# A change to a kernel

A Trainium2 kernel in raw Bass for eight cores. Each change is traced through the code before it is run; then its result is given, and at the end why.

## The inputs

From the reference program:

~~~python
kernel_name = 'mk_prb_d1_jaxref_2048_3ae323'
def setup_inputs(seed: int = 0):
    np.random.seed(seed)
    _w = jnp.asarray
    def _L0_attn_setup():
        import jax, jax.numpy as jnp
        import numpy as np
        import math
        HIDDEN = 2048
        NUM_HEADS = 16
        HEAD_SIZE = HIDDEN // NUM_HEADS
        BATCH = 2
        SEQ = 2048
        key = jax.random.key(seed)
        k_x, k_wq, k_bq, k_wo, k_bo = jax.random.split(key, 5)
        scale_in = 1.0 / math.sqrt(HIDDEN)
        return {'x': jax.random.normal(k_x, (BATCH, SEQ, HIDDEN), dtype=jnp.float32), 'Wqkv': jax.random.normal(k_wq, (HIDDEN, 3 * HIDDEN), dtype=jnp.float32) * scale_in, 'bqkv': jax.random.normal(k_bq, (3 * HIDDEN,), dtype=jnp.float32) * 0.01, 'Wo': jax.random.normal(k_wo, (HIDDEN, HIDDEN), dtype=jnp.float32) * scale_in, 'bo': jax.random.normal(k_bo, (HIDDEN,), dtype=jnp.float32) * 0.01}
    _L0_attn_in = _L0_attn_setup()
    def _L0_ffn_setup():
        import jax, jax.numpy as jnp
        import numpy as np
        QMAX = 127.0
        EPS = 1e-08
        def _quant_dequant(v, axis):
            scale = jnp.max(jnp.abs(v), axis=axis, keepdims=True) / QMAX
            scale = jnp.maximum(scale, EPS)
            q = jnp.clip(jnp.round(v / scale), -QMAX, QMAX)
            return q * scale
        def _ste(v, axis):
            return v + jax.lax.stop_gradient(_quant_dequant(v, axis) - v)
        key = jax.random.key(seed)
        k1, k2, k3 = jax.random.split(key, 3)
        H, I = (2048, 5632)
        x = jax.random.normal(k1, (4, 2048, H), dtype=jnp.float32)
        w_gate_up = jax.random.normal(k2, (2 * I, H), dtype=jnp.float32) * H ** (-0.5)
        w_down = jax.random.normal(k3, (H, I), dtype=jnp.float32) * I ** (-0.5)
        return {'x': x, 'w_gate_up': w_gate_up, 'w_down': w_down}
    _L0_ffn_in = _L0_ffn_setup()
    _d = {
        "L0_attn_x": _L0_attn_in["x"],
        "L0_attn_Wqkv": _L0_attn_in["Wqkv"],
        "L0_attn_bqkv": _L0_attn_in["bqkv"],
        "L0_attn_Wo": _L0_attn_in["Wo"],
        "L0_attn_bo": _L0_attn_in["bo"],
        "L0_ffn_w_gate_up": _L0_ffn_in["w_gate_up"],
        "L0_ffn_w_down": _L0_ffn_in["w_down"],
    }
    _x0 = _d["L0_attn_x"]
    _d["L0_attn_x"] = jax.random.normal(jax.random.fold_in(jax.random.key(seed), 1), (4, 4096, 2048), dtype=_x0.dtype)
    del _x0
    return _d
~~~

## The kernel

This version passes the check below. Parts that the changes do not touch are left out, as marked.

~~~python
import contextlib
import numpy as np
import ml_dtypes
import concourse.bass as bass
import concourse.mybir as mybir
from concourse.bass_utils import run_bass_kernel_spmd
F32 = mybir.dt.float32
F16 = mybir.dt.float16
BF16 = mybir.dt.bfloat16
AF = mybir.ActivationFunctionType
ALU = mybir.AluOpType
AX = mybir.AxisListType
B, S, D = 4, 4096, 2048
NH, HD = 16, 128
DFF = 5632
NCORE = 8
QSC = 1.0 / float(np.sqrt(128.0))
INV127 = float(np.float32(1.0 / 127.0))
EPS_LN = 1e-5
EPS_Q = 1e-8
NT = S // 128
OS = S // 2
ONT = OS // 128
NIC = DFF // 128
# ... lines 25 to 29 left out
RING = 6
NLEAD = RING * 8
NKQ = 16 * 8 + 16 * 4
NUNIT = NKQ + 4 * 32
NJOB = 16 + NR1
def proj_unit(u):
    if u < NLEAD:
        return u % RING, u // RING
    if u < 128:
        return RING + (u - NLEAD) // 8, (u - NLEAD) % 8
    if u < NKQ:
        return 16 + (u - 128) // 4, (u - 128) % 4
    return 32 + 4 * ((u - NKQ) // 32), (u - NKQ) % 32
def item_first(i):
    if i < RING:
        return i
    if i < 16:
        return NLEAD + 8 * (i - RING)
    if i < 32:
        return 128 + 4 * (i - 16)
    return NKQ + 32 * ((i - 32) // 4)
def item_end(i):
    if i < RING:
        return NLEAD - RING + i + 1
    if i < 16:
        return NLEAD + 8 * (i - RING + 1)
    if i < 32:
        return 128 + 4 * (i - 16 + 1)
    return NKQ + 32 * ((i - 32) // 4 + 1)
def proj_order():
    order = []
    u = 0
    for t in range(NT + 1):
        if t < NT:
            order.append(("ln", t))
        order += [("item", k) for k in {3: (0,), 4: (1, 2), 5: (3,), 6: (4, 5)}.get(t, ())]
        if t >= 1:
            order.append(("tr", t - 1))
            if t - 1 >= 3:
                n = (2, 1, 2, 1)[t % 4] if t < NT else NLEAD - u
                order += [("unit", u + i) for i in range(n)]
                u += n
    placed = RING
    turn = -1
    for u in range(NLEAD, NUNIT):
        while placed < 48 and u >= min(item_end(placed - RING) + 1, item_first(placed)):
            order.append(("item", placed))
            placed += 1
        order.append(("unit", u))
        while turn < NJOB and u >= NLEAD and (turn + 2) * (NUNIT - NLEAD) <= (u - NLEAD + 1) * (NJOB + 1):
            order.append(("turn", turn))
            turn += 1
    while turn < NJOB:
        order.append(("turn", turn))
        turn += 1
    return order
def stage_proj(nc, sem, T):
    const_ld = sem("const_ld")
    const_done = sem("const_done")
    x_ld = [sem(f"sa_xld{i}") for i in range(3)]
    bn_step = sem("sa_bn")
    stat_done = sem("sa_stat")
    sd_done = sem("sa_sd")
    rstd_done = sem("sa_rstd")
    coef_done = sem("sa_coef")
    norm_done = sem("sa_norm")
    tr_done = sem("sa_tr")
    tra_done = sem("sa_tra")
    trv_done = sem("sa_trv")
    w_ld = [sem(f"sa_wld{i}") for i in range(3)]
    w_cast = sem("sa_cast")
# ... lines 101 to 111 left out
    sx_st = sem("sa_sxst")
    order = proj_order()
    with contextlib.ExitStack() as es:
        def sb(name, shape, dt, **kw):
            return es.enter_context(nc.sbuf_tensor(name, shape, dt, **kw))
        xnT = sb("sa_xnT", [128, 16 * S], BF16)
        wst = [sb(f"sa_wst{i}", [128, 1024], F32) for i in range(3)]
        wqb = sb("sa_wqb", [128, RING * 2048], BF16)
        kq = [sb(f"sa_kq{i}", [128, 512], BF16) for i in range(4)]
        bvb = [sb(f"sa_bvb{i}", [128, 512], F32) for i in range(2)]
# ... lines 122 to 126 left out
        bn6 = sb("sa_bn6", [128, 2 * 24], F32)
        mv = sb("sa_mv", [128, 2 * NT], F32)
        sdv = sb("sa_sdv", [128, NT], F32)
        rstd = sb("sa_rstd_sb", [128, NT], F32)
        nmr = sb("sa_nmr", [128, NT], F32)
        am = sb("sa_am_sb", [128, NJOB], F32)
        rc = sb("sa_rc_sb", [128, NJOB], F32)
        ps = [es.enter_context(nc.psum_tensor(f"sa_ps{i}", [128, 512], F32))[:] for i in range(4)]
        pt2 = [es.enter_context(nc.psum_tensor(f"sa_pt{i}", [128, 1024], F32)) for i in range(2)]
# ... lines 136 to 138 left out
        def bank(u):
            return ps[u % 4] if u < NLEAD else ps[u % 8]
        def scale_of(j):
            return T.sx_all[:, j:j + 1] if j < 16 else T.s1_all[:, j - 16:j - 15]
        with nc.Block() as block:
            @block.sync
            def _(sync):
                for t in range(NT):
                    if t >= 3:
                        sync.wait_ge(norm_done, t - 2)
                    sync.dma_start(out=x3[t % 3], in_=T.x_in[t * 128:(t + 1) * 128, :]
                                   ).then_inc(x_ld[t % 3], 16)
                for j in range(NJOB):
                    if j < 2:
                        sync.wait_ge(norm_done, NT - 1 + j)
                    else:
                        sync.wait_ge(y_done, j - 1)
# ... lines 156 to 159 left out
            def _(gpsimd):
                def load_half(h):
                    gpsimd.dma_start(out=wst[h % 3][:],
                                     in_=T.wqkv[h // 2, :, (h % 2) * 1024:(h % 2 + 1) * 1024]
                                     ).then_inc(w_ld[h % 3], 16)
                for h in range(3):
                    load_half(h)
                for what, k in order:
                    if what == "item":
                        for h in (2 * k, 2 * k + 1):
                            if h + 3 < 96:
                                gpsimd.wait_ge(w_cast, h + 1)
                                load_half(h + 3)
                    elif what == "unit":
                        item, blk = proj_unit(k)
                        if k < NKQ:
                            gpsimd.wait_ge(kq_done, k + 1)
                            dst = T.kT_st if item < 16 else T.qT_st
                            n = item % 16
                            dst = dst[n * 128:(n + 1) * 128, blk * 512:(blk + 1) * 512]
                        else:
                            v = (item - 32) // 4
                            gpsimd.wait_ge(v_done, k - NKQ + 1)
                            dst = T.v_r[blk, :, 4 * v:4 * v + 4, :]
# ... lines 184 to 188 left out
                        gpsimd.dma_start(out=dst, in_=kq[k % 4][:]).then_inc(out_st[k % 4], 16)
                        if k in (NLEAD, NLEAD + 1):
                            v = k - NLEAD
                            gpsimd.dma_start(out=bvb[v][:],
                                             in_=bass.AP(T.bv_t, v * 512, [[0, 128], [1, 512]])
                                             ).then_inc(bv_ld[v], 16)
                    elif what == "turn" and k >= 0 and k < NJOB:
                        gpsimd.wait_ge(q_done, k + 1)
                        dst = (T.qx_st[k * 128:(k + 1) * 128, :] if k < 16
# ... lines 198 to 209 left out
            def _(tensor):
                tensor.wait_ge(const_ld, 16 * 3)
                for what, k in order:
                    if what == "tr":
                        tensor.wait_ge(norm_done, k + 1)
                        if k >= 2:
# ... lines 216 to 220 left out
                        mm.then_inc(tr_done, 1)
                    if what != "unit":
                        continue
                    u = k
                    item, blk = proj_unit(u)
                    first = u == item_first(item)
                    if not first:
                        tensor.wait_ge(w_cast, 2 * (item + (1 if u < NKQ else 4)))
                    if u < NLEAD and item == 0:
                        tensor.wait_ge(tra_done, 4 * (blk + 1))
                        tensor.wait_ge(trv_done, 4 * (blk + 1))
                    if 4 <= u < NLEAD + 4:
                        tensor.wait_ge(kq_done, u - 3)
                    elif u >= NLEAD + 8:
                        if u - 8 < NKQ:
                            tensor.wait_ge(kq_done, u - 7)
                        else:
                            tensor.wait_ge(v_done, u - 7 - NKQ)
                    for dc in range(16):
                        if first and u < NKQ and dc % 8 == 0:
                            tensor.wait_ge(w_cast, 2 * item + dc // 8 + 1)
                        if first and u >= NKQ and dc % 2 == 0:
                            tensor.wait_ge(w_cast, 2 * item + dc // 2 + 1)
                        if u < NKQ:
                            at = (item % RING) * 2048 + dc * 128
                            mm = tensor.matmul(bank(u), wqb[:, at:at + 128],
                                               xnT[:, dc * S + blk * 512: dc * S + (blk + 1) * 512],
                                               start=(dc == 0), stop=(dc == 15))
                        else:
                            at = ((item + dc // 4) % RING) * 2048 + (dc % 4) * 512
                            mm = tensor.matmul(bank(u),
                                               xnT[:, dc * S + blk * 128: dc * S + (blk + 1) * 128],
                                               wqb[:, at:at + 512],
                                               start=(dc == 0), stop=(dc == 15))
                    mm.then_inc(mm_done, 1)
            @block.scalar
            def _(scalar):
                scalar.dma_start(out=T.bq_sb[:], in_=T.bqkv2).then_inc(const_ld, 16)
                scalar.dma_start(out=T.ident[:], in_=T.ident_in).then_inc(const_ld, 16)
                scalar.dma_start(out=T.mk_sb[:], in_=T.masks_in).then_inc(const_ld, 16)
                scalar.wait_ge(const_done, 5)
                for what, k in order:
                    if what == "ln":
                        scalar.wait_ge(stat_done, k + 1)
                        scalar.activation(out=sdv[:, k:k + 1], in_=mv[:, 2 * k + 1:2 * k + 2],
                                          func=AF.Sqrt, bias=T.eps_c[:]).then_inc(sd_done, 1)
                        scalar.wait_ge(coef_done, k + 1)
                        if k >= 2:
                            scalar.wait_ge(tr_done, k - 1)
                        scalar.activation(out=xnb[k % 2][:], in_=x3[k % 3], func=AF.Identity,
                                          scale=rstd[:, k:k + 1], bias=nmr[:, k:k + 1]
                                          ).then_inc(norm_done, 1)
                    elif what == "tr":
                        scalar.wait_ge(tr_done, k + 1)
                        scalar.activation(out=xnT_r[:, 0:8, k * 128:(k + 1) * 128],
                                          in_=ptr[k % 2][:, 0:8, :], func=AF.Identity
                                          ).then_inc(tra_done, 1)
                    elif what == "unit" and k < NKQ:
                        item, blk = proj_unit(k)
                        col = 16 + item if item < 16 else item - 16
                        scalar.wait_ge(mm_done, k + 1)
                        if k >= 4:
                            scalar.wait_ge(out_st[k % 4], 16 * (k // 4))
                        scalar.activation(out=kq[k % 4][:], in_=bank(k), func=AF.Identity,
                                          scale=1.0 if item < 16 else QSC,
                                          bias=T.bqs_sb[:, col:col + 1]).then_inc(kq_done, 1)
                    elif what == "turn":
                        if 0 <= k < NJOB:
                            scalar.wait_ge(rc_done, k + 1)
                            if k >= 2:
                                scalar.wait_ge(q_done, k - 1)
                            scalar.activation(out=y16[k % 2], in_=xt[k % 2][:],
                                              func=AF.Identity, scale=rc[:, k:k + 1],
                                              bias=T.m16_c[:]).then_inc(y_done, 1)
                        if k + 1 < 16:
                            t = k + 1
                            scalar.wait_ge(x_ld[t % 2], 16 * (11 + t // 2 + 1))
                            scalar.activation(out=xt[t % 2][:], in_=xt[t % 2][:],
                                              func=AF.Identity, scale=rstd[:, t:t + 1],
                                              bias=nmr[:, t:t + 1]).then_inc(n_done, 1)
            @block.vector
            def _(vector):
                vector.memset(T.ones_f[:], 1.0).then_inc(const_done, 1)
                vector.memset(T.eps_c[:], EPS_LN).then_inc(const_done, 1)
                vector.memset(T.m16_c[:], MAGIC16).then_inc(const_done, 1)
                vector.wait_ge(const_ld, 16 * 3)
                vector.tensor_scalar(out=T.bqs_sb[:, 0:16], in0=T.bq_sb[:, 0:16], scalar1=QSC,
                                     scalar2=None, op0=ALU.mult).then_inc(const_done, 1)
                vector.tensor_copy(out=T.bqs_sb[:, 16:32], in_=T.bq_sb[:, 16:32]
                                   ).then_inc(const_done, 1)
                for what, k in order:
                    if what == "ln":
                        vector.wait_ge(x_ld[k % 3], 16 * (k // 3 + 1))
                        s6 = (k % 2) * 24
                        for c in range(4):
                            vector.bn_stats(out=bn6[:, s6 + 6 * c:s6 + 6 * c + 6],
                                            in_=x3[k % 3][:, c * 512:(c + 1) * 512]
                                            ).then_inc(bn_step, 1)
                        vector.wait_ge(bn_step, 4 * (k + 1))
                        vector.bn_aggr(out=mv[:, 2 * k:2 * k + 2], in_=bn6[:, s6:s6 + 24]
                                       ).then_inc(stat_done, 1)
                        vector.wait_ge(sd_done, k + 1)
                        vector.reciprocal(out=rstd[:, k:k + 1], in_=sdv[:, k:k + 1]
                                          ).then_inc(rstd_done, 1)
                        vector.wait_ge(rstd_done, k + 1)
                        vector.scalar_tensor_tensor(out=nmr[:, k:k + 1], in0=mv[:, 2 * k:2 * k + 1],
                                                    scalar=-1.0, in1=rstd[:, k:k + 1],
                                                    op0=ALU.mult, op1=ALU.mult
                                                    ).then_inc(coef_done, 1)
                    elif what == "tr":
                        vector.wait_ge(tr_done, k + 1)
                        vector.tensor_copy(out=xnT_r[:, 8:16, k * 128:(k + 1) * 128],
                                           in_=ptr[k % 2][:, 8:16, :]).then_inc(trv_done, 1)
                    elif what == "item":
                        if k >= RING:
                            vector.wait_ge(mm_done, item_end(k - RING))
                        for h in (2 * k, 2 * k + 1):
                            at = (k % RING) * 2048 + (h % 2) * 1024
                            vector.wait_ge(w_ld[h % 3], 16 * (h // 3 + 1))
                            vector.tensor_copy(out=wqb[:, at:at + 1024], in_=wst[h % 3][:]
                                               ).then_inc(w_cast, 1)
                    elif what == "unit" and k >= NKQ:
                        item, blk = proj_unit(k)
                        v = (item - 32) // 4
                        vector.wait_ge(bv_ld[v % 2], 16 * (v // 2 + 1))
                        vector.wait_ge(mm_done, k + 1)
                        vector.wait_ge(out_st[k % 4], 16 * (k // 4))
                        vector.tensor_add(out=kq[k % 4][:], in0=bank(k), in1=bvb[v % 2][:]
                                          ).then_inc(v_done, 1)
                    elif what == "turn":
                        j = k + 1
                        if j < NJOB:
# ... lines 353 to 365 left out
                        if 0 <= k < NJOB:
# ... lines 367 to 369 left out
                            else:
                                vector.wait_ge(tr_done, NT - 1 + k)
                            vector.tensor_scalar(out=xnb[k % 2][:], in0=y16[k % 2],
                                                 scalar1=-MAGIC16, scalar2=None, op0=ALU.add
                                                 ).then_inc(q_done, 1)
def pair_list():
    out = []
    for u in range(4 * NH):
        qb = u % 4
        out += [(u, 4 * qb + r, 128 * r) for r in range(4)]
        out += [(u, i, 0) for i in range(4 * qb)]
    return out
LEAD = 8
NU = 4 * NIC
NSTEP = LEAD + 4 * NU + 8
W2H = DFF // 2
W2C = W2H // 4
ROWP = 38
QLAG = 14
QW = 11 * 512
DB = [0, 1, 2, 3, 3, 2, 1, 0]
BUF = [0, 1, 0, 1, 1, 0, 1, 0]
NLOAD = [1, 1, 2, 2, 2, 2, 3, 3]
def w2_tick(s):
    t = s - LEAD
    return (t // ROWP, t % ROWP) if 0 <= t < 16 * ROWP else None
def stage_mix(nc, sem, T):
    qx_ld = [sem(f"sb_qxld{i}") for i in range(4)]
    head_ld = [sem("sb_ld0"), sem("sb_ld1")]
    s_done = sem("sb_s")
    exp_done = sem("sb_exp")
    mask_done = sem("sb_mask")
    sum_done = sem("sb_sum")
    pre_done = sem("sb_pre")
    pv_done = sem("sb_pv")
    otf_done = sem("sb_otf")
    den_done = sem("sb_den")
    row_done = sem("sb_row")
    d4_ld = sem("sb_d4ld")
    rcp_done = sem("sb_rcp")
    rc_st = sem("sb_rcst")
    rbs_ld = sem("sb_rbsld")
    ob_done = sem("sb_ob")
    ot_st = [sem("sb_st0"), sem("sb_st1")]
    sx_ld = sem("sc_sxld")
    half_done = sem("sc_half")
    w_ld = [[sem(f"sc_w{n}ld{i}") for i in range(2)] for n in "gu"]
    g_mm = sem("sc_gmm")
    u_mm = sem("sc_umm")
    gd_done = sem("sc_gd")
    th_done = sem("sc_th")
    m_done = sem("sc_m")
    h_done = sem("sc_h")
    ha_done = sem("sc_ha")
    run_done = sem("sc_run")
    h_st = [sem("sc_st0"), sem("sc_st1")]
    w2_ld = sem("sq_ld")
    am_step = sem("sq_am")
    rc_done = sem("sq_rc")
    y_done = sem("sq_y")
    q_done = sem("sq_q")
    qt_done = sem("sq_qt")
    wq_st = sem("sq_st")
    sc_st = sem("sq_scst")
    wo_ld = [sem("sc_wold0"), sem("sc_wold1")]
    wo_cast = sem("sc_wocast")
    bo_ld = sem("sd_bold")
    ot_ld = [sem("sd_otld0"), sem("sd_otld1")]
    wo_mm = sem("sd_mm")
# ... lines 439 to 463 left out
    NP = len(pairs)
    NUA = 4 * NH
    mask_count = [0]
    for u, i, _ in pairs:
        mask_count.append(mask_count[-1] + (1 if i >= 4 * (u % 4) else 0))
    unit_end = [g + 1 for g in range(NP) if g + 1 == NP or pairs[g + 1][0] != pairs[g][0]]
    ends = {g - 1: u for u, g in enumerate(unit_end)}
    def ended(s, late):
        return ends.get(s - late)
    def half_at(s):
        t = s - LEAD
        return (t // 4, (t // 2) % 2, t % 2) if 0 <= t < 4 * NU else None
    def unit_after(s, late):
        t = s - LEAD - late
        return t // 4 if t % 4 == 0 and 0 <= t < 4 * NU else None
    with contextlib.ExitStack() as es:
        def sb(name, shape, dt, **kw):
            return es.enter_context(nc.sbuf_tensor(name, shape, dt, **kw))
        def pp(name, cols):
            return es.enter_context(nc.psum_tensor(name, [128, cols], F32))
# ... lines 484 to 486 left out
        def f32(at, cols):
            return aux[:, at:at + cols]
        def b16(at, cols):
            return aux[:, at:at + cols // 2].bitcast(BF16)
# ... lines 491 to 494 left out
        KT = [wob[:, 4096 * i:4096 * (i + 1)] for i in range(2)]
        VN = [wob[:, 8192 + 4096 * i:8192 + 4096 * (i + 1)] for i in range(2)]
        QT = [wob[:, 16384 + OS * i:16384 + OS * (i + 1)] for i in range(2)]
# ... lines 498 to 530 left out
        d4 = sb("sb_d4", [128, 2 * 4], F32)
        r4 = sb("sb_r4", [128, 2 * 4], F32)
        am8 = sb("sq_am8", [128, 8], F32)
        am = sb("sq_am_sb", [128, 16], F32)
# ... lines 535 to 554 left out
        def pt_r(g, a, b):
            return pt[g % 4].rearrange("p (a c) -> p a c", a=2)[:, :, a:b]
        with nc.Block() as block:
            @block.sync
            def _(sync):
                def load_head(n):
                    bi = n % 2
                    sync.dma_start(out=QT[bi], in_=T.qT_st[n * 128:(n + 1) * 128, :]
                                   ).then_inc(head_ld[bi], 16)
                    sync.dma_start(out=KT[bi], in_=T.kT_st[n * 128:(n + 1) * 128, :]
                                   ).then_inc(head_ld[bi], 16)
                    sync.dma_start(out=VN[bi], in_=T.v_st[n]).then_inc(head_ld[bi], 16)
                def load_qx(b):
                    sync.dma_start(out=qxT_r[:, :, b * 512:(b + 1) * 512],
                                   in_=T.qx_st[b * 512:(b + 1) * 512, :],
                                   transpose=True).then_inc(qx_ld[b], 16)
                def load_w1(c, up):
                    w, r = (w1u, NIC + c) if up else (w1g, c)
                    sync.dma_start(out=w[c % 2].rearrange("p (h i) -> p h i", h=16),
                                   in_=T.w1q_st[r * 128:(r + 1) * 128, :],
                                   transpose=True).then_inc(w_ld[up][c % 2], 16)
                def load_otc(tt):
                    sync.dma_start(out=otc[tt % 2].rearrange("p (c q) -> p c q", c=16),
                                   in_=otT_r[:, :, tt * 128:(tt + 1) * 128]
                                   ).then_inc(ot_ld[tt % 2], 16)
                load_head(0)
                load_w1(0, 0)
                load_qx(0)
                load_w1(0, 1)
                sync.dma_start(out=sxb, in_=bass.AP(T.sxd_t, 0, [[0, 128], [1, OS]])
                               ).then_inc(sx_ld, 16)
                for b in range(1, 4):
                    load_qx(b)
                load_head(1)
                load_w1(1, 0)
                load_w1(1, 1)
                for s in range(NSTEP):
                    u = ended(s, 3)
                    if u is not None and u % 4 == 3 and u // 4 + 2 < NH:
                        sync.wait_ge(pv_done, unit_end[u])
                        load_head(u // 4 + 2)
                    u = unit_after(s, 4)
                    if u is not None and u % 4 == 3 and u // 4 + 2 < NIC:
                        sync.wait_ge(u_mm, u + 1)
                        load_w1(u // 4 + 2, 0)
                        load_w1(u // 4 + 2, 1)
                    tick = w2_tick(s)
                    if tick is not None and tick[1] in (23, 33):
                        n = 2 * tick[0] + (1 if tick[1] == 33 else 0)
                        sync.wait_ge(q_done, 4 * (n + 1))
                        if n >= 1:
                            sync.wait_ge(wq_st, 16 * n)
                        sync.dma_start(out=qnT.rearrange("p (i d) -> p i d", d=128), in_=qn,
                                       transpose=True).then_inc(qt_done, 16)
                    if s == NP + 18:
                        for i in range(2):
                            sync.wait_ge(ot_st[i], 16 * NUA // 2)
                        load_otc(0)
                        load_otc(1)
                    if s == NP + 4:
                        sync.wait_ge(y_done, 8 * 16)
                        sync.wait_ge(den_done, NUA)
                        sync.dma_start(out=wt[:, 0:D], in_=T.wo_in[0:128, :]
                                       ).then_inc(wo_ld[0], 16)
                        sync.dma_start(out=acc, in_=T.wo_in[128:256, :]
                                       ).then_inc(wo_ld[1], 16)
                    if s >= NP + 8 and (s - NP - 8) % 4 == 0:
                        k = (s - NP - 8) // 4 + 2
                        if k < 16:
                            sync.wait_ge(wo_cast, k - 1)
                            sync.dma_start(out=wt[:, 0:D] if k % 2 == 0 else acc,
                                           in_=T.wo_in[k * 128:(k + 1) * 128, :]
                                           ).then_inc(wo_ld[k % 2], 16)
                def load_h(ic):
                    sync.dma_start(out=hld[ic % 2], in_=T.hT_st[ic * 128:(ic + 1) * 128, 0:1024]
                                   ).then_inc(h_ld[ic % 2], 16)
                def load_w2q(v, q):
                    j = 4 * DB[v]
                    sync.dma_start(out=quarter[BUF[v]][q].rearrange("p (k x) -> p k x", k=4),
                                   in_=T.w2T_r[:, j:j + 4, q * 1408:(q + 1) * 1408]
                                   ).then_inc(w2q_ld[BUF[v]][q], 16)
                def load_s2(v):
                    sync.dma_start(out=sb2[BUF[v]],
                                   in_=bass.AP(T.s2d_t, DB[v] * 512, [[0, 128], [1, 512]])
                                   ).then_inc(s2_ld[BUF[v]], 16)
# ... lines 640 to 683 left out
            def _(tensor):
                for s in range(NSTEP):
# ... lines 686 to 707 left out
                    g = s - 2
                    if 0 <= g < NP:
                        u, i, c0 = pairs[g]
                        bi, n = (u // 4) % 2, 512 - c0
# ... lines 712 to 723 left out
                        mm.then_inc(pv_done, 1)
                    if s < NP:
                        u, i, c0 = pairs[s]
                        bi, n = (u // 4) % 2, 512 - c0
# ... lines 728 to 737 left out
                        mm.then_inc(s_done, 1)
                    u = ended(s, 3)
                    if u is not None:
                        tensor.wait_ge(pre_done, u + 1)
# ... lines 742 to 745 left out
                for u in range(4 * ONT):
# ... lines 747 to 757 left out
                    if u < 2:
                        tensor.wait_ge(gd_done, NU - 1 + u)
                    elif u < 4:
                        tensor.wait_ge(m_done, NU - 3 + u)
                    else:
# ... lines 763 to 768 left out
                def down(v, tt, q):
                    w2 = quarter[BUF[v]][q].rearrange("p (k i d) -> p k i d", k=4, i=11)
                    for i in range(11):
                        at = (tt * NIC + 11 * q + i) * 128
                        mm = tensor.matmul(pd[tt], qhT[:, at:at + 128], w2[:, :, i, :],
                                           start=(q == 0 and i == 0), stop=(q == 3 and i == 10))
                    return mm
# ... lines 776 to 796 left out
            def _(scalar):
                for s in range(NSTEP):
                    if s < NP:
                        u, i, c0 = pairs[s]
                        n = 512 - c0
# ... lines 802 to 805 left out
                        scalar.activation(out=pt_r(s, 0, n), in_=ssp_r[:, :, 0:n], func=AF.Exp
                                          ).then_inc(exp_done, 1)
                    u = ended(s, 2)
                    if u is not None:
                        scalar.wait_ge(pv_done, unit_end[u])
                        if u >= 3:
                            scalar.wait_ge(ob_done, u - 2)
                        scalar.activation(out=otf[u % 3], in_=pot[:], func=AF.Identity
                                          ).then_inc(otf_done, 1)
                    u = ended(s, 4)
                    if u is not None:
                        scalar.wait_ge(den_done, u + 1)
# ... lines 818 to 852 left out
                def load_h2(ic):
                    scalar.dma_start(out=hl2[ic % 2],
                                     in_=T.hT_st[ic * 128:(ic + 1) * 128, 1024:2048]
                                     ).then_inc(h2_ld[ic % 2], 16)
# ... lines 857 to 870 left out
            def _(vector):
# ... lines 872 to 875 left out
                for s in range(NSTEP):
                    g = s - 1
                    if 0 <= g < NP:
                        u, i, c0 = pairs[g]
                        n = 512 - c0
# ... lines 881 to 912 left out
                    u = unit_after(s, 4)
                    if u is not None:
                        c = u // 4
                        vector.wait_ge(u_mm, u + 1)
                        vector.wait_ge(gd_done, u + 1)
                        if u >= 1:
                            vector.wait_ge(h_done, u)
                        vector.scalar_tensor_tensor(
                            out=m, in0=pu[u % 2][:], scalar=T.s1_all[:, NIC + c:NIC + c + 1],
                            in1=gd[u % 2], op0=ALU.mult, op1=ALU.mult).then_inc(m_done, 1)
                    u = unit_after(s, 5)
                    if u is not None:
                        c, tb = u // 4, u % 4
                        vector.wait_ge(th_done, u + 1)
                        vector.wait_ge(m_done, u + 1)
                        if tb == 0 and c >= 2:
                            vector.wait_ge(h_st[c % 2], 16 * (c // 2))
                            vector.wait_ge(ha_done, 4 * (c - 1))
                        vector.scalar_tensor_tensor(
                            out=hb[c % 2][:, tb * 512:(tb + 1) * 512], in0=th, scalar=1.0,
                            in1=m, op0=ALU.add, op1=ALU.mult).then_inc(h_done, 1)
                    u = unit_after(s, 7)
                    if u is not None:
                        cs = slice((u % 4) * 512, (u % 4 + 1) * 512)
                        vector.wait_ge(ha_done, u + 1)
                        vector.wait_ge(run_done, max(1, u - 2))
                        vector.tensor_max(out=run[:, cs], in0=ha, in1=run[:, cs]
                                          ).then_inc(run_done, 1)
                    u = ended(s, 8)
                    if u is not None:
                        b4 = (u % 2) * 4
                        vector.wait_ge(d4_ld, 16 * (u + 1))
                        if u >= 2:
                            vector.wait_ge(rc_st, 16 * (u - 1))
                        vector.reciprocal(out=r4[:, b4:b4 + 4], in_=d4[:, b4:b4 + 4]
                                          ).then_inc(rcp_done, 1)
                    u = ended(s, 14)
                    if u is not None:
                        vector.wait_ge(rbs_ld, 16 * (u + 1))
                        vector.wait_ge(otf_done, u + 1)
                        if u >= 2:
                            vector.wait_ge(ot_st[u % 2], 16 * (u // 2))
                        vector.tensor_mul(out=otb[u % 2], in0=otf[u % 3], in1=rbs
                                          ).then_inc(ob_done, 1)
                    tick = w2_tick(s)
                    if tick is not None:
                        j, p = tick
                        k = p - 4 if 4 <= p < 8 else p - 8 if 12 <= p < 16 else None
                        if k is not None:
                            if p == 4:
                                vector.wait_ge(w2_ld, 16 * (3 * j + 1))
                            if p == 12:
                                vector.wait_ge(w2_ld, 16 * (3 * j + 2))
                            vector.reduce_max(out=am8[:, k:k + 1],
                                              in_=wt[:, (k % 4) * W2C:(k % 4 + 1) * W2C],
                                              axis=AX.X, apply_absolute_value=True
                                              ).then_inc(am_step, 1)
                        if p == 16:
                            vector.wait_ge(am_step, 10 * j + 8)
                            vector.reduce_max(out=am[:, j:j + 1], in_=am8[:], axis=AX.X
                                              ).then_inc(am_step, 1)
                            vector.wait_ge(am_step, 10 * j + 9)
                            vector.tensor_scalar(out=sc[:, j:j + 1], in0=am[:, j:j + 1],
                                                 scalar1=INV127, scalar2=EPS_Q, op0=ALU.mult,
                                                 op1=ALU.max).then_inc(am_step, 1)
# ... lines 978 to 981 left out
                        if k is not None:
# ... lines 983 to 986 left out
                            vector.tensor_scalar(out=qn[:, (k % 4) * W2C:(k % 4 + 1) * W2C],
                                                 in0=y16[k % 2], scalar1=-MAGIC16,
                                                 scalar2=None, op0=ALU.add).then_inc(q_done, 1)
                    if s >= NP + 8 and (s - NP - 8) % 4 == 0:
                        k = (s - NP - 8) // 4
                        if k < 16:
                            if k == 0:
                                vector.wait_ge(pv_done, NP)
                                vector.wait_ge(sum_done, NP)
                            if k == 12:
                                vector.wait_ge(wq_st, 16 * 32)
# ... lines 998 to 1089 left out
                        vector.wait_ge(out_st[i], 16 * (u // 2))
                    vector.scalar_tensor_tensor(out=fd[i], in0=pd[tt],
                                                scalar=T.sh_all[:, tok:tok + 1], in1=sb2[BUF[v]],
                                                op0=ALU.mult, op1=ALU.mult).then_inc(fd_done, 1)
                    vector.wait_ge(fd_done, u + 1)
                    vector.wait_ge(t1_done, u + 1)
                    vector.tensor_add(out=fd[i], in0=ab[i], in1=fd[i]).then_inc(ob_fin, 1)
            @block.gpsimd
            def _(gpsimd):
                def load_w2(j, half):
                    gpsimd.dma_start(out=wt, in_=T.w2_in[j * 128:(j + 1) * 128,
                                                            half * W2H:(half + 1) * W2H]
                                     ).then_inc(w2_ld, 16)
                for s in range(NSTEP):
                    u = unit_after(s, 6)
                    if u is not None:
                        c, tb = u // 4, u % 4
                        if tb == 3:
                            gpsimd.wait_ge(h_done, u + 1)
                            gpsimd.dma_start(out=T.hT_st[c * 128:(c + 1) * 128, :],
                                             in_=hb[c % 2]).then_inc(h_st[c % 2], 16)
                    u = ended(s, 4)
                    if u is not None:
                        b4 = (u % 2) * 4
                        gpsimd.wait_ge(row_done, u + 1)
                        if u >= 2:
                            gpsimd.wait_ge(rcp_done, u - 1)
                        gpsimd.dma_start(out=d4[:, b4:b4 + 4], in_=dnr).then_inc(d4_ld, 16)
                    u = ended(s, 8)
                    if u is not None:
                        b4 = (u % 2) * 4
                        gpsimd.wait_ge(rcp_done, u + 1)
                        gpsimd.dma_start(out=bass.AP(T.dnd_t, u * 512, [[4, 128], [1, 4]]),
                                         in_=r4[:, b4:b4 + 4]).then_inc(rc_st, 16)
                    u = ended(s, 10)
                    if u is not None:
                        gpsimd.wait_ge(rc_st, 16 * (u + 1))
                        if u >= 1:
                            gpsimd.wait_ge(ob_done, u)
                        gpsimd.dma_start(out=rbs,
                                         in_=bass.AP(T.dnd_t, u * 512, [[0, 128], [1, 512]])
                                         ).then_inc(rbs_ld, 16)
                    u = ended(s, 15)
                    if u is not None:
                        n, qb = u // 4, u % 4
                        gpsimd.wait_ge(ob_done, u + 1)
                        gpsimd.dma_start(out=T.otT[n * 128:(n + 1) * 128,
                                                   qb * 512:(qb + 1) * 512],
                                         in_=otb[u % 2]).then_inc(ot_st[u % 2], 16)
                    tick = w2_tick(s)
                    if tick is not None:
                        j, p = tick
                        if p == 0 and j == 0:
                            load_w2(0, 0)
                        if p == 8:
                            gpsimd.wait_ge(am_step, 10 * j + 4)
                            load_w2(j, 1)
                        if p == 17:
                            gpsimd.wait_ge(rc_done, j + 1)
                            gpsimd.dma_start(out=bass.AP(T.s2d_t, j * 128, [[1, 128]]),
                                             in_=sc[:, j:j + 1]).then_inc(sc_st, 16)
                        if p == 21:
                            gpsimd.wait_ge(y_done, 8 * j + 4)
                            load_w2(j, 0)
                        if p in (25, 35):
                            half = 1 if p == 25 else 0
                            gpsimd.wait_ge(qt_done, 16 * (2 * j + 2 - half))
                            gpsimd.dma_start(out=T.w2T_st[j, :, half * W2H:(half + 1) * W2H],
                                             in_=qnT).then_inc(wq_st, 16)
                        if p == 31 and j < 15:
                            gpsimd.wait_ge(y_done, 8 * j + 8)
# ... lines 1161 to 1172 left out
                def load_xa(u):
                    v, tt = u // 8, u % 8
                    rs = slice(((v // 4) * 8 + tt) * 128, ((v // 4) * 8 + tt + 1) * 128)
                    cs = slice(DB[v] * 512, (DB[v] + 1) * 512)
                    gpsimd.dma_start(out=xa, in_=T.x_in[rs, cs]).then_inc(xa_ld, 16)
                    gpsimd.dma_start(out=ab[u % 2], in_=T.abuf[rs, cs]).then_inc(ab_ld[u % 2], 16)
# ... lines 1179 to 1204 left out
def build_nc():
    nc = bass.Bass("TRN2", target_bir_lowering=False)
    T = Shared()
    def given(name, shape, dt=F32):
        return nc.dram_tensor(name, shape, dt, kind="ExternalInput")
    def kept(name, shape, dt=BF16):
        return nc.dram_tensor(name, shape, dt, kind="Internal")
# ... lines 1212 to 1221 left out
    T.out = nc.dram_tensor("out", [OS, D], F32, kind="ExternalOutput").ap()
    T.qx_st = kept("qx_st", [OS, D]).ap()
    T.qT_st = kept("qT_st", [D, OS]).ap()
    T.kT_st = kept("kT_st", [D, S]).ap()
    v4 = kept("v_st", [NH, 128, NT, HD]).ap()
    T.v_st = v4.rearrange("n p t h -> n p (t h)")
    T.v_r = v4.rearrange("n p t h -> t p n h")
# ... lines 1229 to 1241 left out
    with contextlib.ExitStack() as top:
        def sem(name):
            return top.enter_context(nc.semaphore(name))
        def sb(name, shape, dt, **kw):
            return top.enter_context(nc.sbuf_tensor(name, shape, dt, **kw))
# ... lines 1247 to 1259 left out
def _masks_np(half):
    m = np.zeros((128, 256), dtype=np.float32)
    i = np.arange(128)[:, None]
    j = np.arange(128)[None, :]
    m[:, 0:128] = (i <= j).astype(np.float32)
    m[:, 128:256] = float(half)
    return m.astype(ml_dtypes.bfloat16)
def _own_rows(half):
    return np.concatenate([np.arange(128 * (2 * k + half), 128 * (2 * k + half) + 128)
                           for k in range(16)])
def _items(wqkv):
    w = wqkv.reshape(16, 128, 3, 2048)
    k = w[:, :, 1].reshape(16, 128, 16, 128).transpose(2, 1, 0, 3)
    q = w[:, :, 0].reshape(16, 128, 16, 128).transpose(2, 1, 0, 3)
    v = w[:, :, 2].reshape(4, 4, 128, 4, 512).transpose(3, 0, 2, 1, 4)
    return np.ascontiguousarray(np.concatenate(
        [k.reshape(16, 128, 2048), q.reshape(16, 128, 2048), v.reshape(16, 128, 2048)]))
def kernel(L0_attn_x, L0_attn_Wqkv, L0_attn_bqkv, L0_attn_Wo, L0_attn_bo,
# ... lines 1278 to 1294 left out
    for c in range(NCORE):
        b, h = c // 2, c % 2
        xp = np.ascontiguousarray(
            np.concatenate([x[b][rows[h]], x[b][rows[1 - h]]], axis=0))
        in_maps.append(dict(
            x=xp, wqkv=items, bqkv2=bqkv2, bv=bv, wo=wo,
            bo=bo1, w1=w1, w2=w2, masks=masks[h], ident=ident))
# ... lines 1302 to 1308 left out
~~~

## The check

Each version is built for the chip and then run in the instruction-level simulator with its race detector on. The run must end, and the outputs must be finite and agree with the reference within bounds. A version can fail by a data race, a semaphore race, a deadlock, NaN or inf, wrong values, a read of memory that it has not written, or a refusal by the build. The simulator fills memory that was never written with NaN and refuses most reads of bytes that still belong to an earlier tile.

## Change 1, to the kernel above

~~~diff
--- before.py
+++ after.py
@@ -59,16 +59,21 @@
 def proj_order():
     order = []
     u = 0
-    for t in range(NT + 1):
+    for t in range(NT + 2):
+        if 0 <= t - 1 < NT:
+            order.append(("norm", t - 1))
         if t < NT:
-            order.append(("ln", t))
-        order += [("item", k) for k in {3: (0,), 4: (1, 2), 5: (3,), 6: (4, 5)}.get(t, ())]
-        if t >= 1:
-            order.append(("tr", t - 1))
-            if t - 1 >= 3:
-                n = (2, 1, 2, 1)[t % 4] if t < NT else NLEAD - u
+            order.append(("stat", t))
+        if 3 <= t < 3 + RING:
+            order.append(("item", t - 3))
+        if t >= 2:
+            order.append(("tr", t - 2))
+            if t - 2 >= 3:
+                n = (2, 1, 2, 1)[(t - 1) % 4] if t - 2 < NT - 1 else NLEAD - u
                 order += [("unit", u + i) for i in range(n)]
                 u += n
+        if t < NT:
+            order.append(("sqrt", t))
     placed = RING
     turn = -1
     for u in range(NLEAD, NUNIT):
@@ -260,10 +265,11 @@
                 scalar.dma_start(out=T.mk_sb[:], in_=T.masks_in).then_inc(const_ld, 16)
                 scalar.wait_ge(const_done, 5)
                 for what, k in order:
-                    if what == "ln":
+                    if what == "sqrt":
                         scalar.wait_ge(stat_done, k + 1)
                         scalar.activation(out=sdv[:, k:k + 1], in_=mv[:, 2 * k + 1:2 * k + 2],
                                           func=AF.Sqrt, bias=T.eps_c[:]).then_inc(sd_done, 1)
+                    elif what == "norm":
                         scalar.wait_ge(coef_done, k + 1)
                         if k >= 2:
                             scalar.wait_ge(tr_done, k - 1)
@@ -309,7 +315,7 @@
                 vector.tensor_copy(out=T.bqs_sb[:, 16:32], in_=T.bq_sb[:, 16:32]
                                    ).then_inc(const_done, 1)
                 for what, k in order:
-                    if what == "ln":
+                    if what == "stat":
                         vector.wait_ge(x_ld[k % 3], 16 * (k // 3 + 1))
                         s6 = (k % 2) * 24
                         for c in range(4):
@@ -319,6 +325,7 @@
                         vector.wait_ge(bn_step, 4 * (k + 1))
                         vector.bn_aggr(out=mv[:, 2 * k:2 * k + 2], in_=bn6[:, s6:s6 + 24]
                                        ).then_inc(stat_done, 1)
+                    elif what == "norm":
                         vector.wait_ge(sd_done, k + 1)
                         vector.reciprocal(out=rstd[:, k:k + 1], in_=sdv[:, k:k + 1]
                                           ).then_inc(rstd_done, 1)
@@ -407,7 +414,7 @@
     row_done = sem("sb_row")
     d4_ld = sem("sb_d4ld")
     rcp_done = sem("sb_rcp")
-    rc_st = sem("sb_rcst")
+    rc_st = [sem("sb_rcst0"), sem("sb_rcst1")]
     rbs_ld = sem("sb_rbsld")
     ob_done = sem("sb_ob")
     ot_st = [sem("sb_st0"), sem("sb_st1")]
@@ -606,7 +613,7 @@
                             sync.wait_ge(wq_st, 16 * n)
                         sync.dma_start(out=qnT.rearrange("p (i d) -> p i d", d=128), in_=qn,
                                        transpose=True).then_inc(qt_done, 16)
-                    if s == NP + 18:
+                    if s == NP + 26:
                         for i in range(2):
                             sync.wait_ge(ot_st[i], 16 * NUA // 2)
                         load_otc(0)
@@ -938,15 +945,15 @@
                         vector.wait_ge(run_done, max(1, u - 2))
                         vector.tensor_max(out=run[:, cs], in0=ha, in1=run[:, cs]
                                           ).then_inc(run_done, 1)
-                    u = ended(s, 8)
+                    u = ended(s, 9)
                     if u is not None:
                         b4 = (u % 2) * 4
                         vector.wait_ge(d4_ld, 16 * (u + 1))
                         if u >= 2:
-                            vector.wait_ge(rc_st, 16 * (u - 1))
+                            vector.wait_ge(rc_st[u % 2], 16 * (u // 2))
                         vector.reciprocal(out=r4[:, b4:b4 + 4], in_=d4[:, b4:b4 + 4]
                                           ).then_inc(rcp_done, 1)
-                    u = ended(s, 14)
+                    u = ended(s, 18)
                     if u is not None:
                         vector.wait_ge(rbs_ld, 16 * (u + 1))
                         vector.wait_ge(otf_done, u + 1)
@@ -1115,21 +1122,21 @@
                         if u >= 2:
                             gpsimd.wait_ge(rcp_done, u - 1)
                         gpsimd.dma_start(out=d4[:, b4:b4 + 4], in_=dnr).then_inc(d4_ld, 16)
-                    u = ended(s, 8)
+                    u = ended(s, 9)
                     if u is not None:
                         b4 = (u % 2) * 4
                         gpsimd.wait_ge(rcp_done, u + 1)
                         gpsimd.dma_start(out=bass.AP(T.dnd_t, u * 512, [[4, 128], [1, 4]]),
-                                         in_=r4[:, b4:b4 + 4]).then_inc(rc_st, 16)
-                    u = ended(s, 10)
-                    if u is not None:
-                        gpsimd.wait_ge(rc_st, 16 * (u + 1))
+                                         in_=r4[:, b4:b4 + 4]).then_inc(rc_st[u % 2], 16)
+                    u = ended(s, 13)
+                    if u is not None:
+                        gpsimd.wait_ge(rc_st[u % 2], 16 * (u // 2 + 1))
                         if u >= 1:
                             gpsimd.wait_ge(ob_done, u)
                         gpsimd.dma_start(out=rbs,
                                          in_=bass.AP(T.dnd_t, u * 512, [[0, 128], [1, 512]])
                                          ).then_inc(rbs_ld, 16)
-                    u = ended(s, 15)
+                    u = ended(s, 19)
                     if u is not None:
                         n, qb = u // 4, u % 4
                         gpsimd.wait_ge(ob_done, u + 1)
~~~

### Trace

1. The hunks in order.
 - `proj_order`: "ln" becomes "stat", "norm" and "sqrt". The loop runs to `NT + 2`, items 0..5 fall at t = 3..8, and "tr" lags by two.
 - Scalar: Sqrt (`sdv`, `sd_done`) under "sqrt"; the Identity into `xnb` under "norm".
 - Vector: `bn6`/`mv` under "stat"; `rstd`/`nmr` under "norm".
 - Mix: `rc_st` becomes two semaphores.
 - Sync: `load_otc` moves from NP+18 to NP+26.
 - Vector: reciprocal late 8→9, `otb` multiply 14→18.
 - Gpsimd: `dnd_t` store 8→9, `rbs` load 10→13, `otT` store 15→19.

2. The new order by hand. t=0: stat0, sqrt0. t=1: norm0, stat1, sqrt1. t=2: norm1, stat2, tr0, sqrt2. t=5: norm4, stat5, item2, tr3, units 0,1, sqrt5. t=32: norm31, tr30, unit 41. t=33: tr31, remaining units. With m = t-2 the counts are (2,1,2,1)[(m+1)%4] for m=3..30: 28 transposes, 42 units, then 6, giving 48 = `NLEAD`. Each tr is followed by the same units as before.

3. Can the three streams block each other? Vector norm(k) waits `sd_done` k+1, which scalar gives at the end of iteration k after `stat_done` k+1 from the same iteration's stat. Scalar norm(k) waits `coef_done` k+1, from vector iteration k+1, and `tr_done` k-1, meaning tr(k-2) in iteration k. Tensor tr(k) in iteration k+2 waits norm(k), one iteration earlier. Sync load t waits `norm_done` t-2, norm(t-3), in iteration t-2; stat(t) needs it in iteration t. Every edge points to an earlier place.

4. Does splitting lose an ordering in `bn6` or `mv`? stat(k) writes slot k%2, last read by `bn_aggr` of k-2. Before it, vector runs norm(k-1) with `wait_ge(sd_done, k)`; scalar gave that after `stat_done` k, so `bn_aggr` of k-2 and k-1 have completed. stat(0) and stat(1) use fresh slots. norm(k) reads `mv` column 2k after `sd_done` k+1, which implies `stat_done` k+1. This matters because the Trainium skill's vector page warns that same-engine reads after writes are unsafe without a semaphore; the semaphore is there.

5. `x3` and `xnb`. Load 3 into `x3[0]` waits norm(0), whose `coef_done` wait follows the bn reads of tile 0. Load 31 waits norm(28). The turn reload j=0 waits `norm_done` 31: `x3[0]` last held tile 30. j=1 waits 32: slot 1 held tile 31. `xnb[k%2]` is rewritten after `tr_done` k-1, that is after tr(k-2). These hold.

6. Do the leading units get their weights? Units 0,1 come at t=5 with items 0,1 at t=3,4. Unit 2 at t=6, item 2 at t=5. Units 3,4 at t=7, item 3 at t=6 and item 4 earlier in t=7. Unit 5 at t=8, item 5 ahead of it. On gpsimd item k loads halves 2k+3 and 2k+4: item 5 needs halves 10 and 11, issued by items 3 and 4; gpsimd item 4 sits behind unit 2 only, which needs half 5. No cycle. Block 1 begins at unit 6 after tr(7), matching `tra_done` 8. Unit 42 waits for 32, so banks 4..7 are free of transposes when unit 52 reaches them. Lines 216-220 are left out; the tr sequence there keeps its order.

7. `rc_st` by parity. Store u is increment u//2+1 on its semaphore. The `rbs` wait for u is 16*(u//2+1): u=0 16, u=1 16, u=63 16*32. The reciprocal for u waits 16*(u//2), the store of u-2, which read the same `r4` half. With unit lengths 4, 8, 12, 16, store u+1 can fall at end(u)+4+9 = end(u)+13, ahead of the `rbs` wait of u in the same step. Does it feed that wait? It raises the other semaphore. Store u+2 falls at +21 at the earliest, after the wait. The skill's DMA page warns about two DMAs in flight sharing one semaphore; here each semaphore has one.

8. `d4_ld` stays single. For a unit of length 4, load u+1 is at end(u)+8, now a step before the reciprocal of u at +9. Are both in flight? Load u+1 waits `row_done` u+2, and the row rewrites the single `dnr`, which load u reads. The row's own waits are left out (818-852); the old schedule already had the two in the same step, with no semaphore between load and reciprocal for that pair, so the move changes no dependency there. `d4` halves are guarded by `rcp_done` u-1.

9. A new inversion: `rbs` load u waits `ob_done` u, the multiply of u-1. With length 4 and e = end(u-1), gpsimd stands at e+17 while the multiply is at e+18. Does vector need anything gpsimd issues at or after e+17 to get there? Multiply u-1 needs `rbs_ld` from e+13 and `ot_st` for u-3, stored long before. Reciprocal u at e+13 uses the `d4` load of e+8. Reciprocal u+1 is at e+21. `h_st` concerns column c-2. `w2_ld` at p=4 comes from p=31 of the previous row, at p=12 from p=8. Sync's `wq_st` at p=33 comes from p=25, and at p=23 from the previous row's p=35. All have more than one step of slack, and the multiply precedes vector's tick code in its step. No cycle on the printed lines.

10. `otf[u%3]`: scalar at end(u)+2 waits `ob_done` u-2, the multiply at end(u-3)+18. Three consecutive lengths sum to at least 24, so scalar is at end(u-3)+26 or later. `otb[u%2]` waits the store of u-2 at end(u-2)+19, while vector is at end(u-2)+30 or later. Clear.

11. The tail. NP=640, NSTEP=720. Last multiply at NP+17, store at NP+18, `load_otc` at NP+26, waiting 16*32 on both. The Wo loads to `wt` and `acc` keep their waits. Sync's `ot_st` wait now precedes Wo load 7 rather than 5; casts 5 and 6 write `wob` 10240..14335, which is `KT`/`VN`, guarded by `pv_done` NP at cast 0. The places of `otc`, `otf`, `otb` are left out, but columns from 20480 are cast 10 onward, still behind the wait.

12. No operand, shape, buffer or arithmetic changes; one semaphore is added. Nothing failing was found. The riskiest new access is the `rbs` load one step ahead of the multiply it awaits, closed by `wait_ge(ob_done, u)` together with vector needing only gpsimd work from e+13 or before. The forecast is a run that ends with unchanged values, with the left-out row and alias lines as the remaining doubt.

Verdict before the run: it passes the check (chance of passing: 87 in 100).

### Result

The version passed the check. It also gave the right result on a Trainium2 chip.

## Why change 1 passed

A near version failed with a semaphore race:

~~~text
SemaphoreRace: Pool (I-38133) waits for semaphore $152 sb_rcst >= 64, which can be met by Pool (I-38130) (incremented it to 64) and also by Pool (I-38132) (incremented it to 80): on hardware the wait may pass after either.
~~~

From that version to this one:

~~~diff
--- before.py
+++ after.py
@@ -415,5 +415,5 @@
     d4_ld = sem("sb_d4ld")
     rcp_done = sem("sb_rcp")
-    rc_st = sem("sb_rcst")
+    rc_st = [sem("sb_rcst0"), sem("sb_rcst1")]
     rbs_ld = sem("sb_rbsld")
     ob_done = sem("sb_ob")
@@ -951,8 +951,8 @@
                         vector.wait_ge(d4_ld, 16 * (u + 1))
                         if u >= 2:
-                            vector.wait_ge(rc_st, 16 * (u - 1))
+                            vector.wait_ge(rc_st[u % 2], 16 * (u // 2))
                         vector.reciprocal(out=r4[:, b4:b4 + 4], in_=d4[:, b4:b4 + 4]
                                           ).then_inc(rcp_done, 1)
-                    u = ended(s, 21)
+                    u = ended(s, 18)
                     if u is not None:
                         vector.wait_ge(rbs_ld, 16 * (u + 1))
@@ -1128,8 +1128,8 @@
                         gpsimd.wait_ge(rcp_done, u + 1)
                         gpsimd.dma_start(out=bass.AP(T.dnd_t, u * 512, [[4, 128], [1, 4]]),
-                                         in_=r4[:, b4:b4 + 4]).then_inc(rc_st, 16)
+                                         in_=r4[:, b4:b4 + 4]).then_inc(rc_st[u % 2], 16)
                     u = ended(s, 13)
                     if u is not None:
-                        gpsimd.wait_ge(rc_st, 16 * (u + 1))
+                        gpsimd.wait_ge(rc_st[u % 2], 16 * (u // 2 + 1))
                         if u >= 1:
                             gpsimd.wait_ge(ob_done, u)
@@ -1137,5 +1137,5 @@
                                          in_=bass.AP(T.dnd_t, u * 512, [[0, 128], [1, 512]])
                                          ).then_inc(rbs_ld, 16)
-                    u = ended(s, 22)
+                    u = ended(s, 19)
                     if u is not None:
                         n, qb = u // 4, u % 4
~~~

The place most likely to break is the normaliser's round trip through `dnd_t` on the Pool queue. Unit lengths are 4, 8, 12 and 16 steps. When unit u+1 has length 4, its store at `ended(s, 9)` falls at end(u)+13. That is the same step as the `rbs` load of unit u at `ended(s, 13)`, and the store's block is written first. So two stores are already issued when the wait for unit u is reached.

The near version shows the effect with one `rc_st`. Its wait for `sb_rcst >= 64` is 16 * (3 + 1), so u = 3, a unit of length 16 followed by unit 4 of length 4. Only the `dnd_t` stores raise `rc_st`, by 16 each, so I-38130 (to 64) and I-38132 (to 80) are the stores of units 3 and 4. The message reports a semaphore race because the store of unit 4, which the wait does not count, is ordered neither after the wait nor after the store of unit 3, which it counts. The skill's DMA page gives the hardware ground, since two DMAs in flight that share one semaphore can fill each other's count.

Here `.then_inc(rc_st[u % 2], 16)` puts unit 4 on the other semaphore, and `gpsimd.wait_ge(rc_st[u % 2], 16 * (u // 2 + 1))` waits for 32 on unit 3's own. The next store of that parity comes at end(u)+21 at the earliest, behind the wait. The other lines that differ move only the `otb` multiply and the `otT` store, which neither raise `rc_st` nor wait on it. The kernel before the change used lates 8 and 10, so store u+1 came at end(u)+12 or later, after the wait at +10.

The trace in hindsight. The forecast was right. Step 7 decided it: it found the store of u+1 ahead of the wait of u, and closed it by the parity semaphores; its 13, 21, 16 and 16*32 recount correctly. Step 12 ranks another access as riskiest, but that does not undo step 7. A false detail, in step 6: "gpsimd item 4 sits behind unit 2 only". Item 4 falls at t=7, behind units 0, 1 and 2, which need halves 0 to 5; with these already loaded by item 1, no cycle follows. Step 11 is loose too: columns 10240..14335 of `wob` lie in `VN` alone, since `KT` ends at 8191. The `pv_done` NP wait it names covers `VN` as well. Step 8 rested partly on the left-out row lines for `d4_ld`, and step 11 on the left-out places of `otc`, `otf` and `otb`. The run reported no fault in either; the separate chip result was also right.

To carry over. When DMA stores and the waits on their completion are moved apart in a software pipeline, compute for the shortest unit whether the next store is issued before the wait; if so, check that it raises a different semaphore or is ordered after the increments that the wait counts.
